# A change to a kernel

A Trainium2 kernel in raw Bass. Each change is traced through the code before it is run; then its result is given, and at the end why.

## The inputs

From the reference program:

~~~python
kernel_name = 'mk_seq_postln_d2_jaxref_r8_1ad02a'
~~~

The reference program's inputs, by name, type and shape:

~~~text
L0_attn_x: float32 [4, 512, 256]
L0_attn_Wq: float32 [256, 256]
L0_attn_Wk: float32 [256, 256]
L0_attn_Wv: float32 [256, 256]
L0_attn_Wo: float32 [256, 256]
L0_attn_Wb: float32 [256, 16]
L0_ffn_amp_w: float32 [256, 256]
L0_ffn_amp_b: float32 [256]
L0_ffn_ph_w: float32 [256, 256]
L0_ffn_ph_b: float32 [256]
L0_ffn_ent_w: float32 [2, 256, 1024]
L0_ffn_ent_b: float32 [2, 1024]
L0_ffn_ent_pw: float32 [2, 1024, 256]
L0_ffn_ent_pb: float32 [2, 256]
L0_ffn_path_w: float32 [2, 2, 256, 256]
L0_ffn_path_b: float32 [2, 2, 256]
L0_ffn_phase: float32 [2, 2, 256]
L0_ffn_ln3_g: float32 [2, 256]
L0_ffn_ln3_b: float32 [2, 256]
L0_ffn_ln4_g: float32 [2, 256]
L0_ffn_ln4_b: float32 [2, 256]
L1_attn_c_attn_w: float32 [288, 256]
L1_attn_c_attn_b: float32 [288]
L1_attn_c_proj_w: float32 [256, 256]
L1_attn_c_proj_b: float32 [256]
L1_ffn_Wg: float32 [256, 8]
L1_ffn_W: float32 [8, 256, 256]
L1_ffn_b: float32 [8, 256]
~~~

## The kernel

This version passes the check below. Parts that the changes do not touch are left out, as marked.

~~~python
import itertools
from contextlib import ExitStack
import numpy as np
import concourse.bass as bass
from concourse import mybir
ALU = mybir.AluOpType
ACT = mybir.ActivationFunctionType
AX = mybir.AxisListType
F32 = mybir.dt.float32
BF16 = mybir.dt.bfloat16
I32 = mybir.dt.int32
P = 128
B, N, D, H = 4, 512, 256, 16
HD = D // H
KD = D // P
R = 32
NT = N // R
G4 = 4
NG = NT // G4
# ... lines 20 to 25 left out
E = 8
# ... lines 27 to 32 left out
    def sem(name):
        held.append(nc.alloc_semaphore(prefix + name))
        return held[-1]
    return sem
def bcast(ap, dims):
    return bass.AP(tensor=ap.tensor, offset=ap.offset, ap=[list(ap.ap[0])] + [list(d) for d in dims])
def rows_bcast(dram, offset, n):
    return bass.AP(tensor=dram.tensor, offset=dram.offset + offset, ap=[[0, P], [1, n]])
# ... lines 41 to 53 left out
def heads_stored(eng, g, i):
    eng.wait_ge(g.q_st[i], 16 * NG // 2)
    eng.wait_ge(g.k_st[i], 16 * 4 * NG // 2)
def phase_qkv(nc, g):
    with ExitStack() as ctx:
        sb = lambda n, s, d=F32: ctx.enter_context(nc.sbuf_tensor(n, s, d))
        sem = semaphores(nc, ctx, "")
# ... lines 61 to 63 left out
        xT = sb("l0_xT", [P, G4, KD, P])
# ... lines 65 to 71 left out
        ld_x, ld_w, ld_i, ld_c = [sem(f"x_loaded{q}") for q in range(NG)], sem("w_loaded"), sem("identity_loaded"), sem("rope_loaded")
# ... lines 73 to 78 left out
        ps = g.ps
# ... lines 80 to 86 left out
        def _(sp):
# ... lines 88 to 90 left out
            sp.dma_start(g.idf[:, :], g.ident_d).then_inc(ld_i, 16)
# ... lines 92 to 98 left out
            for q in range(NG):
                if q == LAST:
                    sp.wait_ge(beta_ok, 2 * NG)
# ... lines 102 to 108 left out
        def _(act):
# ... lines 110 to 112 left out
            def transposed(c):
# ... lines 114 to 116 left out
                nc.scalar.copy(xT[:, c % G4, :, :], ps[:, c % 2, 0:KD * P].rearrange("p (k m) -> p k m", k=KD)).then_inc(xT_sb, 1)
            def rows(c):
# ... lines 119 to 121 left out
                nc.scalar.copy(qk[:, c % 8, :], ps[:, 2 + c % 2, :]).then_inc(qk_sb, 1)
            def k_operands(c):
                q, o = c // G4, c % G4 * R
                act.wait_ge(kT_ps, c + 1)
                nc.scalar.copy(g.KT[:, :, c, :], ps[:, 6, :].rearrange("p (g m) -> p g m", g=HG)).then_inc(kk_sb, 1)
                if q >= 2 and c % G4 == 0:
                    act.wait_ge(g.k_st[q % 2], 16 * 4 * (q // 2))
                nc.scalar.copy(QKT[q % 2][:, 4:8, :, o:o + R], ps[:, 6, :].rearrange("p (x b i) -> p x b i", x=4, b=B)).then_inc(kk_sb, 1)
            def exp(q):
                be = g.beta[:, q * G4:(q + 1) * G4, :]
                act.wait_ge(v_sb, (q + 1) * G4)
                nc.scalar.activation(be, be, ACT.Exp, scale=-1.0).then_inc(bexp, 1)
# ... lines 134 to 137 left out
            def k_rows(q):
                act.wait_ge(kn_ok, q + 1)
                nc.scalar.copy(g.VK[:, q * G4:(q + 1) * G4, :, HD:2 * HD], g.KBP[:, q * G4:(q + 1) * G4, :, 0:HD]).then_inc(kr_ok, 1)
# ... lines 141 to 155 left out
            act.wait_ge(kk_sb, 2 * G4 * NG)
# ... lines 157 to 166 left out
        def key_rows(eng, engine, q):
# ... lines 168 to 171 left out
            engine.tensor_tensor(g.KBP[:, gs, :, 0:HD], kv, bcast(ss[:, :, :], [[H, G4], [1, H], [0, HD]]), ALU.mult).then_inc(kn_ok, 1)
            eng.wait_ge(kn_ok, q + 1)
            eng.wait_ge(beta_ok, 2 * q + 2)
            engine.tensor_tensor(g.KBP[:, gs, :, HD:2 * HD], g.KBP[:, gs, :, 0:HD], bcast(g.beta[:, gs, :], [[H, G4], [1, H], [0, HD]]), ALU.mult).then_inc(kb_ok, 1)
        @block.vector
        def _(dve):
# ... lines 178 to 205 left out
            def beta_steps(q):
                be = g.beta[:, q * G4:(q + 1) * G4, :]
                dve.wait_ge(bexp, q + 1)
                nc.vector.tensor_scalar(be, be, 0.5, 0.5, ALU.mult, ALU.add).then_inc(beta_ok, 1)
                dve.wait_ge(beta_ok, 2 * q + 1)
                nc.vector.reciprocal(be, be).then_inc(beta_ok, 1)
            def keys(q):
# ... lines 213 to 217 left out
                nc.vector.reciprocal(ss[:, :, :], ss[:, :, :]).then_inc(rs_ok, 1)
# ... lines 219 to 311 left out
    ps = g.ps
# ... lines 313 to 315 left out
        sb = lambda n, s, d=F32: both.enter_context(nc.sbuf_tensor(n, s, d))
# ... lines 317 to 326 left out
def delta_blocks(nc, g, ps, UW, VC, IS, eye, own):
    with ExitStack() as ctx:
        sb = lambda n, s, d=F32: ctx.enter_context(nc.sbuf_tensor(n, s, d))
        sem = semaphores(nc, ctx, "")
# ... lines 331 to 385 left out
        def _(pe):
# ... lines 387 to 404 left out
            def columns():
                pe.wait_ge(g.early_ld, 16 * len(VECS))
                nc.tensor.transpose(bank("cols")[:, 0:NVEC], g.vec_rows[0:NVEC, :], g.idf[0:NVEC, 0:NVEC]).then_inc(e_ps, 1)
# ... lines 408 to 415 left out
            def ent_products(l):
                pe.wait_ge(e_ok, E_AT[f"T{l}_3"] + 1)
                for m in range(KD):
# ... lines 419 to 421 left out
                    nc.tensor.matmul(o[:, m * P:(m + 1) * P], g.idf[:, :], g.idf[:, :], start=False, stop=True).then_inc(e_ps, 1)
# ... lines 423 to 451 left out
        def _(dve):
# ... lines 453 to 459 left out
            for x in range(2):
                dve.wait_ge(l_ok[x], 16 * 2 * B)
                for j in range(0, CH, 4):
                    lj = L[:, x, j:j + 4, :, j + 1:]
                    nc.vector.tensor_tensor(lj, lj, bcast(bl[:, j:j + 4, H2 * x:H2 * x + H2], [[H, 4], [1, H2], [0, CH - 1 - j]]), ALU.mult).then_inc(la_ok, 1)
# ... lines 465 to 483 left out
        def _(act):
            for u in range(2 * NP):
# ... lines 486 to 488 left out
                for b in range(2, B):
                    diagonal(nc.scalar.copy, u, b).then_inc(at_ok[1], 1)
            def taken(step, dst, n):
                act.wait_ge(e_ps, E_AT[step] + 1)
                nc.scalar.copy(dst, e_bank(step)[:, 0:n]).then_inc(e_ok, 1)
# ... lines 494 to 508 left out
            for u in range(NP):
                act.wait_ge(uw_ps, u + 1)
                uw_rows(nc.scalar.copy, u).then_inc(uw_ok[1], 1)
# ... lines 512 to 515 left out
            for u in range(NP + 1, 2 * NP, 2):
                act.wait_ge(uw_ps, u + 1)
                uw_rows(nc.scalar.copy, u).then_inc(uw_ok[1], 1)
# ... lines 519 to 521 left out
        def _(pool):
# ... lines 523 to 537 left out
            for f in range(2):
                nc.gpsimd.tensor_copy(IS[:, f, :, :, :].rearrange("p q b e -> p (q b) e"), bcast(eye[:, :], [[0, 2 * B], [1, HD]])).then_inc(start_ok, 1)
# ... lines 540 to 571 left out
def delta_scan(nc, g, ps, UW, VA, VC, IS, eye, own, NV, NB2, OT):
    with ExitStack() as ctx:
        sem = semaphores(nc, ctx, "")
        mask_ld, ones_ok = sem("mask_loaded"), sem("ones_rows")
        g.maskq = g.forever.enter_context(nc.sbuf_tensor("mask_q_rows", [P, N], F32, side="right"))
        g.QS, g.KS = (g.ring.enter_context(nc.sbuf_tensor(n, [P, g.NS, HG, N], F32, side="right")) for n in ("q_heads", "kb_heads"))
# ... lines 578 to 580 left out
        side = lambda n, s, d=F32: g.ring.enter_context(nc.sbuf_tensor(f"l0_{n}", s, d, side="right"))
# ... lines 582 to 589 left out
        def _(pe):
            def ent_product(m, k):
                o = ent_psum(f"W1_{m}")
                nc.tensor.matmul(o[:, 0:D], g.ewT1[:, k, m * P:(m + 1) * P], g.epw[1][:, k, :], start=(k == 0), stop=False)
                if k == KF - 1:
                    nc.tensor.matmul(o[:, m * P:(m + 1) * P], g.idf[:, :], g.idf[:, :], start=False, stop=True).then_inc(g.e_ps, 1)
# ... lines 596 to 632 left out
        def _(dve):
# ... lines 634 to 639 left out
            for s in range(NB2):
# ... lines 641 to 643 left out
                for f in range(2):
# ... lines 645 to 647 left out
                    nc.vector.tensor_tensor(VA[:, s % NV, f, :, :, :, :].rearrange("p j q b e -> p j q (b e)"), ps[:, 4 * f:4 * f + 4, 0:2 * WB].rearrange("p j (q n) -> p j q n", q=2),
                                            bcast(own[:, s % 2, :], [[0, 4], [0, 2], [1, WB]]), ALU.mult).then_inc(vn_ok[f], 1)
# ... lines 650 to 652 left out
        def _(act):
            for m in range(KD):
                act.wait_ge(g.e_ps, E_AT[f"W1_{m}"] + 1)
                nc.scalar.copy(g.Wf2[:, 1, m, :], ent_psum(f"W1_{m}")[:, 0:D]).then_inc(g.e_ok, 1)
# ... lines 657 to 742 left out
        sb = lambda n, s, d=F32: ctx.enter_context(nc.sbuf_tensor(f"{name}_{n}", s, d))
# ... lines 744 to 758 left out
class Attention:
    def __init__(self, nc, g, ctx, name, OT, QT, KT, streamed, max_row, va, PT, QM, sb):
        sem = semaphores(nc, ctx, f"{name}_")
# ... lines 762 to 765 left out
        self.zero_ok, self.row_ps, self.row_ok = sem("max_rows_zeroed"), sem("score_rows_psum"), sem("score_rows_read")
# ... lines 767 to 778 left out
    def tensor(self, pe, beside_first_rows, rows_stored=None):
        def scoresT(G, u, i, part):
            b, gq, j = G // HG, G % HG, 2 * (u % 2) + i
            if part == 0:
                if SCORE_AT[G, u, i] >= 4:
                    pe.wait_ge(self.x_ok, SCORE_AT[G, u, i] - 3)
                if u == SCORE_ORDER[0] and i == 0:
                    pe.wait_ge(self.row_ok, ROW_AT[G, UNITS, 0] + 1)
# ... lines 787 to 793 left out
        def rows(G, u, i, part):
            b, gq, j = G // HG, G % HG, 2 * (u % 2) + i
            if part == 0:
                if ROW_AT[G, u, i] >= 4:
                    pe.wait_ge(self.row_ok, ROW_AT[G, u, i] - 3)
# ... lines 799 to 806 left out
        def maxT(G):
            pe.wait_ge(self.row_ok, max(ROW_AT[G, UNITS, 0] - 3, ROW_AT[G, ROW_SEQ[-1], 1] + 1))
# ... lines 809 to 826 left out
        def step(S, row):
            for part in range(2):
                for i in range(2):
                    for G, u in S:
                        if part < len(KEYS[u // 2]):
                            scoresT(G, u, i, part)
                    for G, u in row:
                        if part < len(ROWS[u]):
                            rows(G, u, i, part)
# ... lines 836 to 850 left out
    def vector(self, dve):
        dve.wait_ge(self.zero_ok, 1)
        for n, (G, u, i) in enumerate(ROW_AT):
            b, gq = G // HG, G % HG
            dve.wait_ge(self.row_ps, n + 1)
            if u < UNITS:
                c = SLOT * (2 * (u % 2) + i) + self.max_row
                for t, o in ROWS[u]:
                    w = (t + 1) * P
                    last = self.nc.vector.tensor_tensor_reduce(out=self.junk[:, n % 4, o:o + w], in0=self.g.ps[:, self.row_bank(G, u, i), o:o + w], in1=self.g.maskq[:, N - w:N], scale=-1.0,
                                                          scalar=3.0e38, op0=ALU.add, op1=ALU.min, accum_out=self.mx[:, G % 2, t, c:c + 1])
                last.then_inc(self.row_ok, 1)
            else:
                if G >= 2:
                    dve.wait_ge(self.e_ps, 2 * UNITS * (G - 1))
                self.nc.vector.tensor_tensor(self.QM[:, G % 2, :], self.QT(b, gq), self.g.ps[:, self.row_bank(G, UNITS, 0), :], ALU.add).then_inc(self.row_ok, 1)
    def scalar(self, act):
        for n, (G, u, i) in enumerate(SCORE_AT):
# ... lines 869 to 875 left out
            else:
                _, q0, q1 = PV_TURNS[i]
                act.wait_ge(self.pv_ok, len(PV_TURNS) * G + i + 1)
                self.nc.scalar.copy(self.OT[:, gq, q0 // R:q1 // R, R * b:R * b + R], self.g.ps[:, self.e_bank(G, UNITS, i), q0:q1].rearrange("p (c i) -> p c i", i=R)).then_inc(self.x_ok, 1)
# ... lines 880 to 888 left out
class LayerNorm:
    def __init__(self, nc, ctx, name, eps, ring=4):
        self.nc, self.ring = nc, ring
        sb = lambda n, s: ctx.enter_context(nc.sbuf_tensor(f"{name}_{n}", s, F32))
        sem = semaphores(nc, ctx, f"{name}_")
        self.eps = eps
        self.st, self.mv, self.sd, self.rs = sb("stats", [P, ring, 6]), sb("mean_var", [P, ring, 2]), sb("std", [P, ring, 1]), sb("rstd", [P, ring, 1])
        self.nm, self.nm_ok = sb("neg_mean_rstd", [P, ring, 1]), sem("neg_mean_rstd_ok")
        self.st_ok, self.mv_ok, self.sd_ok, self.rs_ok, self.y_ok = sem("stats_ok"), sem("mean_var_ok"), sem("std_ok"), sem("rstd_ok"), sem("normalized")
    def stats(self, dve, n, x):
        nc, s = self.nc, n % self.ring
        if n >= self.ring:
            dve.wait_ge(self.y_ok, n + 1 - self.ring)
        nc.vector.bn_stats(self.st[:, s, :], x).then_inc(self.st_ok, 1)
# ... lines 903 to 910 left out
    def rstd(self, dve, n):
        dve.wait_ge(self.sd_ok, n + 1)
        self.nc.vector.reciprocal(self.rs[:, n % self.ring, :], self.sd[:, n % self.ring, :]).then_inc(self.rs_ok, 1)
# ... lines 914 to 918 left out
    def apply_act(self, act, n, out, x):
        s = n % self.ring
        act.wait_ge(self.nm_ok, n + 1)
        self.nc.scalar.activation(out, x, ACT.Identity, scale=self.rs[:, s, :], bias=self.nm[:, s, :]).then_inc(self.y_ok, 1)
# ... lines 923 to 926 left out
def phase_out_proj(nc, g, OT):
    with ExitStack() as ctx:
        sb = lambda n, s, d=F32: ctx.enter_context(nc.sbuf_tensor(f"l1p_{n}", s, d))
        sem = semaphores(nc, ctx, "l1p_")
        ps = g.ps
        W, bias = g.cpT, g.cpb
        rec, on, onT = sb("inv_sum", [P, 2, H]), sb("heads", [P, 2, D]), sb("headsT", [P, 2, KD, P])
        o_ps, rec_ok, on_ok, t_ps, t_sb, y_ps, u_ok, b_ok = (sem("rows_psum"), sem("inv_sum_ok"), sem("heads_ok"), sem("headsT_psum"), sem("headsT_sbuf"),
                                                           sem("proj_psum"), sem("residual_added"), sem("bias_added"))
        zero, zero_ok = sb("zeros", [P, ZW]), sem("zeros_ok")
        gate_ld, x_ps, x_sb = sem("gate_loaded"), sem("xT_psum"), sem("xT_sbuf")
        ln = LayerNorm(nc, ctx, "l1p", g.eps[:, 0:1])
        block = ctx.enter_context(nc.Block())
        LAG = 7
        @block.sync
        def _(sp):
            sp.dma_start(g.Wg[:, :, :], g.d["L1_ffn_Wg"].rearrange("(k p) n -> p k n", p=P)).then_inc(gate_ld, 16)
            sp.wait_ge(zero_ok, 1)
# ... lines 945 to 951 stand in the diff
            sp.wait_ge(g.zero_st, 16 * NZERO)
        @block.tensor
        def _(pe):
            def rows(c):
                if c >= 2:
                    pe.wait_ge(on_ok, c - 1)
                for q in range(HG):
                    last = nc.tensor.transpose(ps[:, c % 2, q * P:(q + 1) * P], OT[:, q, c, :], g.idf[:, :])
                last.then_inc(o_ps, 1)
            def headsT(c):
# ... lines 962 to 964 left out
                for k in range(KD):
                    last = nc.tensor.transpose(ps[:, 2 + c % 2, k * P:(k + 1) * P], on[:, c % 2, k * P:(k + 1) * P], g.idf[:, :])
                last.then_inc(t_ps, 1)
            def project(c):
                pe.wait_ge(t_sb, c + 1)
                if c >= 2:
                    pe.wait_ge(u_ok, c - 1)
# ... lines 972 to 974 left out
            def xpose(c):
                pe.wait_ge(ln.y_ok, c + 1)
                if c:
                    pe.wait_ge(x_sb, c)
                for k in range(KD):
                    last = nc.tensor.transpose(ps[:, 6, k * P:(k + 1) * P], g.XR[:, c, k * P:(k + 1) * P], g.idf[:, :])
                last.then_inc(x_ps, 1)
            def logits(c):
# ... lines 983 to 985 left out
                for k in range(KD):
                    last = nc.tensor.matmul(ps[:, 7, c * E:(c + 1) * E], g.xTm[:, c, k, :], g.Wg[:, k, :], start=(k == 0), stop=(k == KD - 1))
# ... lines 988 to 1003 left out
        def _(dve):
            def heads(c):
# ... lines 1006 to 1009 left out
                nc.vector.reciprocal(rec[:, c % 2, :], v[:, :, HD]).then_inc(rec_ok, 1)
                dve.wait_ge(rec_ok, c + 1)
                nc.vector.tensor_tensor(on[:, c % 2, :].rearrange("p (h e) -> p h e", h=H), v[:, :, 0:HD],
                                        bcast(rec[:, c % 2, :], [[1, H], [0, HD]]), ALU.mult).then_inc(on_ok, 1)
            def residual(c):
                dve.wait_ge(y_ps, c + 1)
                dve.wait_ge(b_ok, c + 1)
                nc.vector.tensor_tensor(g.X[:, c, :], g.X[:, c, :], ps[:, 4 + c % 2, 0:D], ALU.add).then_inc(u_ok, 1)
            for c in range(NT + 4):
                if c < NT:
                    heads(c)
                if 4 <= c:
                    ln.rstd(dve, c - 4)
                if 2 <= c < NT + 2:
                    residual(c - 2)
                if 4 <= c:
                    ln.shift(dve, c - 4)
                if 2 <= c < NT + 2:
                    dve.wait_ge(u_ok, c - 1)
                    ln.stats(dve, c - 2, g.X[:, c - 2, :])
                    ln.mean_var(dve, c - 2)
        @block.scalar
        def _(act):
            for c in range(NT + LAG):
                if c < NT:
# ... lines 1035 to 1037 left out
                    nc.scalar.copy(onT[:, c % 2, :, :], ps[:, 2 + c % 2, 0:KD * P].rearrange("p (k m) -> p k m", k=KD)).then_inc(t_sb, 1)
# ... lines 1039 to 1042 left out
                if c >= LAG:
                    act.wait_ge(x_ps, c - LAG + 1)
                    nc.scalar.copy(g.xTm[:, c - LAG, :, :], ps[:, 6, 0:KD * P].rearrange("p (k m) -> p k m", k=KD)).then_inc(x_sb, 1)
# ... lines 1046 to 1065 left out
def load_vectors(sp, g):
    for n, w in VECS:
        v = g.d["L0_ffn_" + n]
        sp.dma_start(g.vec_rows[VEC0[n]:VEC0[n] + w, :], bass.AP(tensor=v.tensor, offset=v.offset, ap=[[P, w], [1, P]])).then_inc(g.early_ld, 16)
# ... lines 1070 to 1078 left out
def phase_proj_weights(nc, g, OT):
    with ExitStack() as ctx:
        sb = lambda n, s, d=F32: ctx.enter_context(nc.sbuf_tensor(f"l0p_{n}", s, d))
        sem = semaphores(nc, ctx, "l0p_")
        ps = g.ps
# ... lines 1084 to 1095 left out
        o_ps, rec_ok, on_ok, t_ps, t_sb, y_ps, u_ok = (sem("rows_psum"), sem("inv_sum_ok"), sem("heads_ok"), sem("headsT_psum"), sem("headsT_sbuf"), sem("proj_psum"), sem("residual_added"))
# ... lines 1097 to 1099 left out
        ln = LayerNorm(nc, ctx, "l0p", g.eps[:, 0:1])
# ... lines 1101 to 1116 left out
        def _(pe):
# ... lines 1118 to 1123 left out
            def project(c):
# ... lines 1125 to 1127 left out
                if c >= 2:
                    pe.wait_ge(u_ok, c - 1)
# ... lines 1130 to 1257 left out
        def _(dve):
            def heads(c):
# ... lines 1260 to 1263 left out
                nc.vector.reciprocal(rec[:, c % 2, :], hv[:, :, HD]).then_inc(rec_ok, 1)
                dve.wait_ge(rec_ok, c + 1)
                nc.vector.tensor_tensor(on[:, c % 2, :].rearrange("p (h e) -> p h e", h=H), hv[:, :, 0:HD], bcast(rec[:, c % 2, :], [[1, H], [0, HD]]), ALU.mult).then_inc(on_ok, 1)
            def tile(c):
                if 4 <= c:
                    ln.rstd(dve, c - 4)
                if 2 <= c < NT + 2:
# ... lines 1271 to 1273 left out
                    nc.vector.tensor_tensor(g.X[:, c - 2, :], g.X[:, c - 2, :], ps[:, 4 + c % 2, 0:D], ALU.add).then_inc(u_ok, 1)
# ... lines 1275 to 1278 left out
                if 2 <= c < NT + 2:
                    dve.wait_ge(u_ok, c - 1)
# ... lines 1281 to 1286 left out
            def step(ins):
                n[0] += 1
                ins.then_inc(mod_st, 1)
                dve.wait_ge(mod_st, n[0])
# ... lines 1291 to 1311 left out
            def path_weights(l):
                o = ready(f"mod{l}")
                dve.wait_ge(g.path_ld, 16 * 4)
                nc.vector.tensor_tensor(pw[:, l, 0, :, :], pw[:, l, 0, :, :], bcast(o[:, 0:D], [[0, KD], [1, D]]), ALU.mult).then_inc(path_st, 1)
                nc.vector.tensor_tensor(pw[:, l, 1, :, :], pw[:, l, 1, :, :], bcast(o[:, D:], [[0, KD], [1, D]]), ALU.mult).then_inc(free(f"mod{l}"), 1)
# ... lines 1317 to 1320 left out
                for k in range(KD):
                    wd = Wf[2 * l + 1][:, k, k * P:(k + 1) * P]
                    nc.vector.tensor_tensor(wd, wd, g.idf[:, :], ALU.add).then_inc(path_st, 1)
# ... lines 1324 to 1405 left out
        def _(act):
            def tile(c):
                if c < NT:
# ... lines 1409 to 1411 left out
                    nc.scalar.copy(onT[:, c % 2, :, :], ps[:, 2 + c % 2, 0:KD * P].rearrange("p (k m) -> p k m", k=KD)).then_inc(t_sb, 1)
# ... lines 1413 to 1419 left out
            def next_T(s, m):
                n = f"A{s}_{m}"
                nc.scalar.copy(A[s - 1][:, m, 0:D + s - 1], ready(n)[:, 0:D + s - 1]).then_inc(free(n), 1)
            def next_M(s):
                dst = g.M[:, :, (s - 1) * D:s * D] if s < 4 else g.M4[:, :, :]
                nc.scalar.copy(dst, ready(f"M{s}").rearrange("p (k n) -> p k n", k=KD)).then_inc(free(f"M{s}"), 1)
# ... lines 1426 to 1428 left out
            nc.scalar.copy(A[0][:, :, 0:D], ready("A1").rearrange("p (k n) -> p k n", k=KD)).then_inc(free("A1"), 1)
# ... lines 1430 to 1449 left out
            nc.scalar.copy(g.DR[:, :], ready("D4")[:, 0:D]).then_inc(free("D4"), 1)
# ... lines 1451 to 1458 left out
        def _(pool):
# ... lines 1460 to 1462 left out
            nc.gpsimd.tensor_tensor(cen[:, 0, :], cen[:, 0, :], g.idf[:, :], ALU.add).then_inc(const_ok, 1)
# ... lines 1464 to 1481 left out
def phase_ffn(nc, g):
    with ExitStack() as ctx:
        sb = lambda n, s, d=F32: ctx.enter_context(nc.sbuf_tensor(f"ffn_{n}", s, d))
        sem = semaphores(nc, ctx, f"ffn_")
        ps = g.ps
# ... lines 1487 to 1489 left out
        xT = sb("xT", [P, 4, KD, P])
# ... lines 1491 to 1496 left out
        m_ps, sq_ok, ie_ok, ch_ok, sr_ok = sem("products_psum"), sem("squares_summed"), sem("inner_products_sbuf"), [sem(f"deviation_sums{q}") for q in range(NG)], sem("deviation_roots")
        y_ps, y_sq, s4_ok, r4_ok, hz_ok, xb_ok, fx_ok = (sem("y_psum"), sem("y_squares"), sem("std4_ok"), sem("rstd4_ok"), sem("h_rows"), sem("x_plus_beta"), sem("x_plus_h"))
        ln = LayerNorm(nc, ctx, "ffnln", g.eps[:, 0:1])
# ... lines 1500 to 1508 left out
        def _(pe):
# ... lines 1510 to 1586 left out
            def l1_x(c):
                n = L1T + 5 + c
                pe.wait_ge(t_sb, n - 1)
                pe.wait_ge(ln.y_ok, c + 1)
# ... lines 1591 to 1602 left out
        def _(act):
            def l1_weights(j):
# ... lines 1605 to 1607 left out
                if j == 0:
                    act.wait_ge(h0_ok, NG)
                    act.wait_ge(w_pad, 1)
                if j < 2:
                    nc.scalar.copy(g.wq[:, :, 2 * j:2 * j + 2, :, 0:HD].rearrange("p k x j e -> p k (x j) e"), src.rearrange("p k (h e) -> p k h e", e=HD)).then_inc(t_sb, 1)
                elif j == 2:
                    nc.scalar.copy(g.wq[:, :, HG, :, 0:HD], bass.AP(tensor=src.tensor, offset=src.offset, ap=[list(src.ap[0]), [P, KD], [0, 4], [1, HD]]))
                    nc.scalar.copy(g.wq[:, :, HG, 0:2, V_ROW:V_ROW + HD // 2], src[:, :, HD:2 * HD].rearrange("p k (s e) -> p k s e", s=2)).then_inc(t_sb, 1)
                else:
                    nc.scalar.copy(g.cpT[:, :, (j - 3) * P:(j - 2) * P], src).then_inc(t_sb, 1)
            def l1_x(c):
                n = L1T + 5 + c
                act.wait_ge(t_ps, n + 1)
                nc.scalar.copy(g.xT1[:, :, :, c * R:(c + 1) * R], ps[:, n % 2, 0:KD * P].rearrange("p (k b i) -> p k b i", k=KD, b=B)).then_inc(t_sb, 1)
            def evac(kind, c):
                n = T_AT[kind, c]
                act.wait_ge(t_ps, n + 1)
                if kind == "s":
                    if c >= 2:
                        act.wait_ge(y_ps, 4 * (c - 1))
                    nc.scalar.copy(sT[:, c % 2, :], ps[:, n % 2, 0:P]).then_inc(t_sb, 1)
                else:
# ... lines 1630 to 1632 left out
                    nc.scalar.copy(dst, ps[:, n % 2, 0:KD * P].rearrange("p (k m) -> p k m", k=KD)).then_inc(t_sb, 1)
# ... lines 1634 to 1709 left out
        def _(dve):
# ... lines 1711 to 1736 left out
                def step(ins):
                    n[0] += 1
                    ins.then_inc(ch_ok[q], 1)
                    if n[0] not in (1, 5, 13, 14):
                        dve.wait_ge(ch_ok[q], n[0])
# ... lines 1742 to 1764 left out
            def last_rows(c):
                dve.wait_ge(s4_ok, c + 1)
                nc.vector.reciprocal(rs[:, c:c + 1], sd[:, c:c + 1]).then_inc(r4_ok, 1)
# ... lines 1768 to 1770 left out
                dve.wait_ge(xb_ok, c + 1)
# ... lines 1772 to 1807 left out
        def _(pool):
            for c in range(NT):
                pool.wait_ge(t_ps, T_AT["x", c] + 1)
                nc.gpsimd.tensor_tensor(g.X[:, c, :], g.X[:, c, :], g.gb_last[:, 1, :], ALU.add).then_inc(xb_ok, 1)
            pool.wait_ge(h0_ok, NG)
            nc.gpsimd.memset(g.wq[:, :, :, :, :], 0.0).then_inc(w_pad, 1)
V_ROW = HD + 1
def load_l1_qkv(sp, g):
# ... lines 1816 to 1821 left out
    cb = d["L1_attn_c_attn_b"]
    sp.dma_start(g.qk_bias[:, :], g.slot_one_d).then_inc(g.l1_ld, 16)
    sp.wait_ge(g.l1_ld, 16 * 5)
    for j in range(4):
        for x in range(HG + 1):
            o = HD * (4 * x + j) if x < HG else D
            sp.dma_start(g.qk_bias[SLOT * j:SLOT * j + HD, x:x + 1], bass.AP(tensor=cb.tensor, offset=o, ap=[[1, HD], [1, 1]])).then_inc(g.l1_ld, 16)
    for s in range(2):
        r = SLOT * s + V_ROW
        sp.dma_start(g.qk_bias[r:r + HD // 2, HG:HG + 1], bass.AP(tensor=cb.tensor, offset=D + HD + HD // 2 * s, ap=[[1, HD // 2], [1, 1]])).then_inc(g.l1_ld, 16)
    sp.dma_start(g.cpb[:, :], rows_bcast(d["L1_attn_c_proj_b"], 0, D)).then_inc(g.l1_ld, 16)
L1_LOADS = 5 + 4 * (HG + 1) + 3
def phase_l1_qkv(nc, g):
    with ExitStack() as ctx:
        sem = semaphores(nc, ctx, f"l1q_")
        ps = g.ps
        q_ps, q_sb, v_ps, v_ok, one = sem("qT_psum"), sem("qT_sbuf"), sem("v_psum"), sem("v_ok"), sem("ones")
# ... lines 1839 to 1841 left out
        def _(pe):
            def values(b):
# ... lines 1844 to 1846 left out
                for t in range(4):
                    last = nc.tensor.transpose(ps[:, 6 + b % 2, t * P:(t + 1) * P], g.KT1[:, b, t * P:(t + 1) * P], g.idf[:, :])
# ... lines 1849 to 1862 left out
                dst = g.QT1[:, x, b, :] if x < HG else g.KT1[:, b, :]
                nc.scalar.activation(dst, ps[:, 4 + u % 2, :], ACT.Identity, bias=g.qk_bias[:, x:x + 1]).then_inc(q_sb, 1)
        @block.vector
        def _(dve):
            nc.vector.memset(g.VA1[:, :, HD:2 * HD], 1.0).then_inc(one, 1)
            for b in range(B):
                dve.wait_ge(v_ps, b + 1)
# ... lines 1870 to 1876 stand in the diff
ROUTE = list(itertools.accumulate((0, NT, E * E, NTS, NT, P)))
def phase_moe(nc, g):
    with ExitStack() as ctx:
        sb = lambda n, s, d=F32: ctx.enter_context(nc.sbuf_tensor(f"moe_{n}", s, d))
        sem = semaphores(nc, ctx, f"moe_")
        ps = g.ps
        We, be, XR, rt = g.We, g.be, g.XR, g.route
        lim, below, tile_no, row_no, before = (rt[:, ROUTE[i]:ROUTE[i + 1]] for i in range(5))
        lg, pr, oh = sb("logits", [P, NT, E]), sb("exps", [P, NT, E]), sb("choice", [P, NT, E])
        mxl, sm, first = sb("max", [P, NT]), sb("sum", [P, NT]), sb("first_rank", [P, NT])
        run = sb("choices_so_far", [P, 2, NT, E])
        cm, tl, tm, st, en = (sb("over_limit", [P, E, NT]), sb("tiles", [P, E]), sb("tiles_below", [P, E, E]), sb("first_tile", [P, E]), sb("end_tile", [P, E]))
# ... lines 1889 to 1896 stand in the diff
        head_ok = sem("first_tiles_copied")
        or_ok, gt, ex_ok, id_ok, pre_ps, cnt_ps, slot_ok, expert_ok = (sem("order_ok"), sem("gate_steps"), sem("exps_ok"), sem("row_numbers"), sem("before_psum"), sem("count_psum"),
                                                                      sem("slots_ok"), sem("experts_ok"))
        sorted_st, x_ld = sem("rows_sorted"), [sem(f"sorted_loaded{i}") for i in range(len(LOADS))]
        t_ps, t_sb, y_ps, u_ok, row_ok = sem("sortedT_psum"), sem("sortedT_sbuf"), sem("expert_psum"), sem("residual_added"), sem("row_int_ok")
        out_st = g.out_stored
        ln = LayerNorm(nc, ctx, "moeln", g.eps[:, 0:1], 8)
# ... lines 1904 to 1906 left out
        def _(sp):
            sp.wait_ge(sorted_st, 16 * NT)
            for i, (t0, n) in enumerate(LOADS):
                if i % 2 == 0:
                    sp.dma_start(xs[:, t0:t0 + n, :], g.sorted_d[t0 * P:(t0 + n) * P].rearrange("(t p) n -> p t n", p=P)).then_inc(x_ld[i], 16)
# ... lines 1912 to 1914 left out
        def _(pe):
            pe.wait_ge(gt, 6)
            pe.wait_ge(g.route_ld, 16)
            nc.tensor.matmul(ps[:, 0, 0:NT * E], before, oh[:, :, :].rearrange("p c e -> p (c e)"), start=True, stop=False)
            pe.wait_ge(gt, 10)
            pe.wait_ge(head_ok, 4)
# ... lines 1921 to 1939 stand in the diff
            def sortedT(t):
                pe.wait_ge(x_ld[load_of[t]], 16)
                if t == 0:
                    pe.wait_ge(slot_ok, 1)
                if t >= 2:
                    pe.wait_ge(t_sb, t - 1)
                for k in range(KD):
                    last = nc.tensor.transpose(ps[:, 2 + t % 2, k * P:(k + 1) * P], xs[:, t, k * P:(k + 1) * P], g.idf[:, :])
                last.then_inc(t_ps, 1)
            def product(t):
# ... lines 1950 to 1958 stand in the diff
                if t + 1 < NTS:
                    sortedT(t + 1)
                product(t)
        @block.scalar
# ... lines 1963 to 1971 stand in the diff
                    act.dma_start(xs[:, t0:t0 + n, :], g.sorted_d[t0 * P:(t0 + n) * P].rearrange("(t p) n -> p t n", p=P)).then_inc(x_ld[i], 16)
            for t in range(NTS + 5):
                if t < NTS:
                    act.wait_ge(t_ps, t + 1)
                    if t >= 2:
                        act.wait_ge(y_ps, t - 1)
                    nc.scalar.copy(xT[:, t % 2, :, :], ps[:, 2 + t % 2, 0:KD * P].rearrange("p (k m) -> p k m", k=KD)).then_inc(t_sb, 1)
                if 2 <= t < NTS + 2:
                    ln.std(act, t - 2)
                if 5 <= t:
# ... lines 1982 to 2001 stand in the diff
                pool.wait_ge(ln.y_ok, t + 1)
                pool.wait_ge(row_ok, t + 1)
                nc.gpsimd.indirect_dma_start(out=g.out.rearrange("b n d -> (b n) d"), out_offset=bass.IndirectOffsetOnAxis(ap=row[:, t:t + 1], axis=0), in_=yo[:, t % 4, :], in_offset=None,
                                             bounds_check=B * N - 1, oob_is_err=False).then_inc(out_st[t % 4], 16)
        @block.vector
        def _(dve):
            per_tile = lambda t: bcast(t[:, :], [[1, NT], [0, E]])
            n = [0]
            def step(ins):
                n[0] += 1
                ins.then_inc(gt, 1)
                dve.wait_ge(gt, n[0])
            dve.wait_ge(g.logits_ps, 1)
            step(nc.vector.tensor_copy(lg[:, :, :], ps[:, 7, 0:NT * E].rearrange("p (c e) -> p c e", c=NT)))
            step(nc.vector.tensor_reduce(mxl[:, :], lg[:, :, :], AX.X, ALU.max))
            step(nc.vector.tensor_tensor(lg[:, :, :], lg[:, :, :], per_tile(mxl), ALU.subtract))
            dve.wait_ge(or_ok, E)
            step(nc.vector.scalar_tensor_tensor(out=oh[:, :, :], in0=lg[:, :, :], scalar=0.0, in1=bcast(order[:, :], [[0, NT], [1, E]]), op0=ALU.is_equal, op1=ALU.mult))
            step(nc.vector.tensor_reduce(first[:, :], oh[:, :, :], AX.X, ALU.max))
            step(nc.vector.tensor_tensor(oh[:, :, :], oh[:, :, :], per_tile(first), ALU.is_equal))
            was = oh
            for i in range(4):
                z, now = 1 << i, run[:, (i + 1) % 2, :, :]
                nc.vector.tensor_copy(now[:, 0:z, :], was[:, 0:z, :]).then_inc(head_ok, 1)
                step(nc.vector.tensor_tensor(now[:, z:, :], was[:, z:, :], was[:, 0:NT - z, :], ALU.add))
                dve.wait_ge(head_ok, i + 1)
# ... lines 2028 to 2035 stand in the diff
            step(nc.vector.tensor_reduce(tl[:, :], cm[:, :, :], AX.X, ALU.add))
            step(nc.vector.tensor_tensor(tm[:, :, :], bcast(tl[:, :], [[0, E], [1, E]]), below.rearrange("p (e x) -> p e x", e=E), ALU.mult))
            step(nc.vector.tensor_reduce(st[:, :], tm[:, :, :], AX.X, ALU.add))
            dve.wait_ge(pre_ps, 1)
            step(nc.vector.scalar_tensor_tensor(out=pf[:, :, :], in0=bcast(st[:, :], [[0, NT], [1, E]]), scalar=float(P), in1=ps[:, 0, 0:NT * E].rearrange("p (c e) -> p c e", c=NT),
                                                op0=ALU.mult, op1=ALU.add))
# ... lines 2042 to 2050 stand in the diff
            step(nc.vector.tensor_scalar(ef[:, :], ef[:, :], float(E - 1), None, ALU.min))
            nc.vector.tensor_copy(expert[:, :], ef[:, :]).then_inc(expert_ok, 1)
# ... lines 2053 to 2066 stand in the diff
                    ln.mean_var(dve, t)
def program(nc, g, upto=99):
    with ExitStack() as ctx:
        sb = lambda n, s, d=F32: ctx.enter_context(nc.sbuf_tensor(n, s, d))
        g.ps = ctx.enter_context(nc.psum_tensor("psum", [P, 8, 512], F32))
        g.out_stored = [ctx.enter_context(nc.semaphore(f"output_stored{i}")) for i in range(4)]
        g.X = sb("x_rows", [P, NT, D])
        g.idf = sb("identity", [P, P])
# ... lines 2075 to 2084 left out
        late = [0, KD * B * N]
# ... lines 2086 to 2092 left out
        with ExitStack() as c2:
            sb2 = lambda n, s, d=F32: c2.enter_context(nc.sbuf_tensor(n, s, d))
# ... lines 2095 to 2100 left out
            g.x_ld = ctx.enter_context(nc.semaphore("x_loaded_again"))
            g.vec_rows = sb2("vector_rows", [NVEC, P])
            with ExitStack() as c3:
                g.kt_or_probs = c3.enter_context(nc.sbuf_tensor("kT_or_probs", [P, 2 * 4 * PTW], F32))
# ... lines 2105 to 2111 left out
                g.Wf2, g.cols, g.ebias = (ctx.enter_context(nc.sbuf_tensor(n, s, F32, side="right")) for n, s in (("ent_products", [P, 2, KD, D]), ("vector_columns", [P, NVEC]), ("ent_bias", [P, 2, KD])))
# ... lines 2113 to 2115 left out
            g.ca, g.cp, g.cpb, g.qk_bias = (ctx.enter_context(nc.sbuf_tensor(n, s, F32, side="right")) for n, s in (("c_attn", [P, 3, D]), ("c_proj", [P, KD, D]), ("c_proj_b", [P, D]), ("qk_bias", [P, HG + 1])))
# ... lines 2117 to 2119 left out
            with ExitStack() as raw:
                g.pw = raw.enter_context(nc.sbuf_tensor("path_w", [P, 2, 2, KD, D], F32))
# ... lines 2122 to 2127 left out
        g.We, g.Wg = sb("expert_w", [P, KD, E, D]), sb("gate_w", [P, KD, E])
        g.route_ld, g.zero_st = ctx.enter_context(nc.semaphore("routing_consts_loaded")), ctx.enter_context(nc.semaphore("sorted_zeroed"))
        g.we_ld, g.logits_ps = ctx.enter_context(nc.semaphore("expert_weights_loaded")), ctx.enter_context(nc.semaphore("logits_psum"))
        g.xTm = g.rows32k[:, 0:NT * KD * P].rearrange("p (c k m) -> p c k m", c=NT, k=KD)
        with ExitStack() as c2:
            sb2 = lambda n, s, d=F32: c2.enter_context(nc.sbuf_tensor(n, s, d))
            OT = sb2("l1_heads_out", [P, HG, NT, P])
            with ExitStack() as c3:
                g.QT1 = c3.enter_context(nc.sbuf_tensor("l1_q_heads", [P, HG, B, N], F32, side="right"))
# ... lines 2137 to 2143 stand in the diff
        phase_moe(nc, g)
def consts():
    low = np.float32(-3e38)
    q, k = np.arange(P)[:, None], np.arange(P)[None, :]
    slot = np.arange(P)[:, None] % SLOT
    col, own = np.arange(HD)[None, :], np.arange(2 * B * HD)[None, :]
    inv = (1.0 / (np.float32(10000.0) ** (np.arange(0, HD, 2, dtype=np.float32) / np.float32(HD)))).astype(np.float32)
    th = (np.arange(N, dtype=np.float32)[:, None] * inv).astype(np.float32)
    cos, sin = np.cos(th), np.sin(th)
    lay = lambda a: np.ascontiguousarray(np.tile(a.reshape(NT, R, HD).transpose(1, 0, 2), (B, 1, 1)), dtype=np.float32)
    return {
        "ident": np.eye(P, dtype=np.float32),
        "maskq": np.concatenate([np.zeros((P, N - P), np.float32), np.where(k > q, low, np.float32(0))], 1),
        "chain": np.concatenate([np.where(slot == col, 1, 0), np.where(slot >= HD, -1, 0),
                                 np.where((q // R == own // HD % B) & (q % R // CH == own // (B * HD)), 1, 0)], 1).astype(np.float32),
        "route": np.concatenate([np.tile(P * np.arange(NT), (P, 1)), np.tile(np.tril(np.ones((E, E)), -1).reshape(1, -1), (P, 1)), np.tile(np.arange(NTS), (P, 1)),
                                 2 * B * N - (N * (q // R) + R * np.arange(NT)[None, :] + q % R), q < k], 1).astype(np.float32),
        "ones": np.ones((1, N), np.float32),
# ... lines 2162 to 2164 left out
_INS = ["L0_attn_x", "L0_attn_Wq", "L0_attn_Wk", "L0_attn_Wv", "L0_attn_Wo", "L0_attn_Wb", "L0_ffn_amp_w", "L0_ffn_amp_b",
        "L0_ffn_ph_w", "L0_ffn_ph_b", "L0_ffn_ent_w", "L0_ffn_ent_b", "L0_ffn_ent_pw", "L0_ffn_ent_pb", "L0_ffn_path_w",
        "L0_ffn_path_b", "L0_ffn_phase", "L0_ffn_ln3_g", "L0_ffn_ln3_b", "L0_ffn_ln4_g", "L0_ffn_ln4_b",
        "L1_attn_c_attn_w", "L1_attn_c_attn_b", "L1_attn_c_proj_w", "L1_attn_c_proj_b", "L1_ffn_Wg", "L1_ffn_W", "L1_ffn_b"]
def build(nc, arrays, upto=99):
# ... lines 2170 to 2173 left out
    g.ident_d, g.maskq_d, g.slot_one_d, g.chain_d, g.route_d, g.ones_d, g.cos_d, g.sin_d = (d[n] for n in ("ident", "maskq", "slot_one", "chain", "route", "ones", "cos", "sin"))
    g.out = nc.dram_tensor("out_0_dram", (B, N, D), F32, kind="ExternalOutput").ap()
    scratch = lambda n, s, t: nc.dram_tensor(n, s, t, kind="Internal").ap()
    g.heads_d = scratch("heads_scratch", (2, P, HG * B * N), F32)
    g.gram_d, g.inv_d = scratch("gram_scratch", (2, P, 2, NT * P), F32), scratch("inverse_scratch", (2, P, CH * P), F32)
    g.beta_d = scratch("beta_scratch", (P, NT * H), F32)
    g.sorted_d = scratch("sorted_scratch", (NTS * P, XW), F32)
# ... lines 2181 to 2190 left out
~~~

## The check

Each version is built for the chip and then run in the instruction-level simulator with its race detector on. The run must end, and the outputs must be finite and agree with the reference within bounds. A version can fail by a data race, a semaphore race, a deadlock, NaN or inf, wrong values, a read of memory that it has not written, or a refusal by the build. The simulator fills memory that was never written with NaN and refuses most reads of bytes that still belong to an earlier tile.

## Change 1, to the kernel above

~~~diff
--- before.py
+++ after.py
@@ -945,7 +945,7 @@
             for i in range(NZERO):
                 sp.dma_start(bass.AP(tensor=g.sorted_d.tensor, offset=g.sorted_d.offset + i * P * ZW, ap=[[ZW, P], [1, ZW]]), zero[:, :]).then_inc(g.zero_st, 16)
             sp.dma_start(g.route[:, :], g.route_d).then_inc(g.route_ld, 16)
-            sp.dma_start(g.be[:, :], g.d["L1_ffn_b"]).then_inc(g.we_ld, 16)
+            sp.dma_start(g.be[:, :, :].rearrange("p e n -> p (e n)"), bass.AP(tensor=g.d["L1_ffn_b"].tensor, offset=g.d["L1_ffn_b"].offset, ap=[[0, 1], [1, E * D]])).then_inc(g.we_ld, 16)
             for e in range(E):
                 sp.dma_start(g.We[:, :, e, :], g.d["L1_ffn_W"][e].rearrange("(k p) n -> p k n", p=P)).then_inc(g.we_ld, 16)
             sp.wait_ge(gate_ld, 16)
@@ -1870,7 +1870,7 @@
                 src = ps[:, 6 + b % 2, :].rearrange("p (t s e) -> p t s e", t=4, s=4)[:, :, 0:2, V_ROW:V_ROW + HD // 2]
                 nc.vector.tensor_copy(g.VA1[:, 4 * b:4 * b + 4, 0:HD].rearrange("p t (s e) -> p t s e", s=2), src).then_inc(v_ok, 1)
 NTS = NT + E - 1
-XW = 2 * D + 2
+XW = D + 2
 LOADS = [(t, 1) for t in range(4)] + [(t, 2) for t in range(4, 12, 2)] + [(12, 4), (16, 4), (20, 3)]
 NZERO, ZW = NTS, XW
 NFILL = 10
@@ -1889,8 +1889,7 @@
         pf, pos, slot = sb("slots", [P, NT, E]), sb("slot", [P, NT]), sb("slot_int", [P, NT], I32)
         te, expert = sb("tiles_past", [P, NTS, E]), sb("tile_expert", [P, NTS], I32)
         ef = sb("tile_expert_f", [P, NTS])
-        cb, cT = sb("combine", [P, NT, E]), sb("combineT", [E, NT, P])
-        ct_ps, ct_sb, b_ps, xb_ok = sem("combineT_psum"), sem("combineT_sbuf"), sem("bias_psum"), sem("bias_added")
+        most_sent = sem("most_rows_sent")
         order, ones = sb("order", [P, E]), sb("ones", [P, P])
         xs, row = sb("sorted_rows", [P, NTS, XW]), sb("row_int", [P, NTS], I32)
         xT, yo = sb("sorted_T", [P, 2, KD, P]), sb("out_rows", [P, 4, D])
@@ -1921,19 +1920,8 @@
             pe.wait_ge(or_ok, E + 1)
             nc.tensor.matmul(ps[:, 1, 0:E], ones[:, :], run[:, 0, NT - 1, :], start=True, stop=True).then_inc(cnt_ps, 1)
             nc.tensor.matmul(ps[:, 0, E:NT * E], ones[:, :], run[:, 0, 0:NT - 1, :].rearrange("p c e -> p (c e)"), start=False, stop=True).then_inc(pre_ps, 1)
-            pe.wait_ge(gt, 13)
             pe.wait_ge(g.we_ld, 16 * (1 + E))
-            for q in range(NG):
-                for j in range(G4):
-                    last = nc.tensor.transpose(ps[0:E, 2 + q, j * P:(j + 1) * P], cb[:, q * G4 + j, :], g.idf[:, :])
-                last.then_inc(ct_ps, 1)
-            for c in range(NT):
-                if c % G4 == 0:
-                    pe.wait_ge(ct_sb, c // G4 + 1)
-                if c >= 2:
-                    pe.wait_ge(xb_ok, c - 1)
-                nc.tensor.matmul(ps[:, 6 + c % 2, 0:D], cT[:, c, :], be[:, :], start=True, stop=True).then_inc(b_ps, 1)
-            pe.wait_ge(xb_ok, NT)
+            pe.wait_ge(most_sent, 1)
             for i in range(NFILL):
                 nc.tensor.matmul(ps[:, 6 + i % 2, :], g.idf[:, :], We[:, i % 2, 0:2, :].rearrange("p e n -> p (e n)"), start=True, stop=True)
             pe.wait_ge(expert_ok, 1)
@@ -1950,9 +1938,10 @@
                 e = pe.value_load(expert[0:1, t:t + 1], min_val=0, max_val=E - 1)
                 if t >= 2:
                     pe.wait_ge(u_ok, t - 1)
+                nc.tensor.matmul(ps[:, 4 + t % 2, 0:D], ones[0:1, :], be[:, bass.ds(e, 1), :].rearrange("p e n -> p (e n)"), start=True, stop=False)
                 pe.wait_ge(t_sb, t + 1)
                 for k in range(KD):
-                    last = nc.tensor.matmul(ps[:, 4 + t % 2, 0:D], xT[:, t % 2, k, :], We[:, k, bass.ds(e, 1), :].rearrange("p e n -> p (e n)"), start=(k == 0), stop=(k == KD - 1))
+                    last = nc.tensor.matmul(ps[:, 4 + t % 2, 0:D], xT[:, t % 2, k, :], We[:, k, bass.ds(e, 1), :].rearrange("p e n -> p (e n)"), start=False, stop=(k == KD - 1))
                 last.then_inc(y_ps, 1)
             sortedT(0)
             for t in range(NTS):
@@ -1963,9 +1952,6 @@
         def _(act):
             act.wait_ge(gt, 3)
             nc.scalar.activation(pr[:, :, :], lg[:, :, :], ACT.Exp).then_inc(ex_ok, 1)
-            for q in range(NG):
-                act.wait_ge(ct_ps, q + 1)
-                nc.scalar.copy(cT[:, q * G4:(q + 1) * G4, :], ps[0:E, 2 + q, :].rearrange("p (c m) -> p c m", c=G4)).then_inc(ct_sb, 1)
             act.wait_ge(sorted_st, 16 * NT)
             for i, (t0, n) in enumerate(LOADS):
                 if i % 2:
@@ -1982,20 +1968,21 @@
                     s = t - 5
                     if s >= 4:
                         act.wait_ge(out_st[s % 4], 16 * (s // 4))
-                    ln.apply_act(act, s, yo[:, s % 4, :], xs[:, s, D:2 * D])
+                    ln.apply_act(act, s, yo[:, s % 4, :], xs[:, s, 0:D])
         @block.gpsimd
         def _(pool):
             for e in range(E):
                 nc.gpsimd.memset(order[:, e:e + 1], float(E - e)).then_inc(or_ok, 1)
             nc.gpsimd.memset(ones[:, :], 1.0).then_inc(or_ok, 1)
             pool.wait_ge(g.route_ld, 16)
-            nc.gpsimd.tensor_copy(XR[:, :, 2 * D + 1], row_no).then_inc(id_ok, 1)
+            nc.gpsimd.tensor_copy(XR[:, :, D + 1], row_no).then_inc(id_ok, 1)
             pool.wait_ge(g.zero_st, 16 * NZERO)
             pool.wait_ge(gt, 12)
             pool.wait_ge(id_ok, 1)
             pool.wait_ge(slot_ok, 1)
             for c in range(NT):
-                pool.wait_ge(xb_ok, c + 1)
+                if c == NT - 4:
+                    nc.gpsimd.memset(order[:, 0:1], 0.0).then_inc(most_sent, 1)
                 nc.gpsimd.indirect_dma_start(out=g.sorted_d, out_offset=bass.IndirectOffsetOnAxis(ap=slot[:, c:c + 1], axis=0), in_=XR[:, c, :], in_offset=None,
                                              bounds_check=NTS * P - 1, oob_is_err=False).then_inc(sorted_st, 16)
             for t in range(NTS):
@@ -2028,8 +2015,7 @@
                 was = now
             dve.wait_ge(ex_ok, 1)
             step(nc.vector.tensor_reduce(sm[:, :], pr[:, :, :], AX.X, ALU.add))
-            step(nc.vector.reciprocal(XR[:, :, 2 * D], sm[:, :]))
-            step(nc.vector.tensor_tensor(cb[:, :, :], oh[:, :, :], bcast(XR[:, 0, 2 * D:2 * D + 1], [[XW, NT], [0, E]]), ALU.mult))
+            step(nc.vector.reciprocal(XR[:, :, D], sm[:, :]))
             dve.wait_ge(cnt_ps, 1)
             dve.wait_ge(g.route_ld, 16)
             step(nc.vector.tensor_tensor(cm[:, :, :], bcast(ps[:, 1, 0:E], [[1, E], [0, NT]]), bcast(lim, [[0, E], [1, NT]]), ALU.is_gt))
@@ -2042,9 +2028,6 @@
             step(nc.vector.tensor_tensor(pf[:, :, :], pf[:, :, :], oh[:, :, :], ALU.mult))
             step(nc.vector.tensor_reduce(pos[:, :], pf[:, :, :], AX.X, ALU.add))
             nc.vector.tensor_copy(slot[:, :], pos[:, :]).then_inc(slot_ok, 1)
-            for c in range(NT):
-                dve.wait_ge(b_ps, c + 1)
-                nc.vector.tensor_tensor(XR[:, c, D:2 * D], XR[:, c, 0:D], ps[:, 6 + c % 2, 0:D], ALU.add).then_inc(xb_ok, 1)
             step(nc.vector.tensor_tensor(en[:, :], st[:, :], tl[:, :], ALU.add))
             step(nc.vector.tensor_tensor(te[:, :, :], bcast(tile_no, [[1, NTS], [0, E]]), bcast(en[:, :], [[0, NTS], [1, E]]), ALU.is_ge))
             step(nc.vector.tensor_reduce(ef[:, :], te[:, :, :], AX.X, ALU.add))
@@ -2053,14 +2036,14 @@
             for t in range(NTS + 3):
                 if t < NTS:
                     dve.wait_ge(x_ld[load_of[t]], 16)
-                    nc.vector.tensor_scalar(row[:, t:t + 1], xs[:, t, 2 * D + 1:2 * D + 2], -1.0, float(2 * B * N), ALU.mult, ALU.add).then_inc(row_ok, 1)
+                    nc.vector.tensor_scalar(row[:, t:t + 1], xs[:, t, D + 1:D + 2], -1.0, float(2 * B * N), ALU.mult, ALU.add).then_inc(row_ok, 1)
                     dve.wait_ge(y_ps, t + 1)
-                    nc.vector.scalar_tensor_tensor(out=xs[:, t, D:2 * D], in0=ps[:, 4 + t % 2, 0:D], scalar=xs[:, t, 2 * D:2 * D + 1], in1=xs[:, t, D:2 * D], op0=ALU.mult, op1=ALU.add).then_inc(u_ok, 1)
+                    nc.vector.scalar_tensor_tensor(out=xs[:, t, 0:D], in0=ps[:, 4 + t % 2, 0:D], scalar=xs[:, t, D:D + 1], in1=xs[:, t, 0:D], op0=ALU.mult, op1=ALU.add).then_inc(u_ok, 1)
                 if 3 <= t:
                     ln.rstd(dve, t - 3)
                 if t < NTS:
                     dve.wait_ge(u_ok, t + 1)
-                    ln.stats(dve, t, xs[:, t, D:2 * D])
+                    ln.stats(dve, t, xs[:, t, 0:D])
                 if 3 <= t:
                     ln.shift(dve, t - 3)
                 if t < NTS:
@@ -2137,7 +2120,7 @@
                 g.KT1 = c3.enter_context(nc.sbuf_tensor("l1_k_heads", [P, B, N], F32, side="right"))
                 phase_l1_qkv(nc, g)
                 phase_attention(nc, g, "l1", OT, lambda b, gq: g.QT1[:, gq, b, :], lambda b, gq: g.KT1[:, b, :], False, HD, lambda b, kb, h: g.VA1[:, 4 * b + kb, :])
-            g.XR, g.route, g.be = (ctx.enter_context(nc.sbuf_tensor(n, s, F32, side="right")) for n, s in (("rows_and_choice", [P, NT, XW]), ("routing_consts", [P, ROUTE[-1]]), ("expert_b", [E, D])))
+            g.XR, g.route, g.be = (ctx.enter_context(nc.sbuf_tensor(n, s, F32, side="right")) for n, s in (("rows_and_choice", [P, NT, XW]), ("routing_consts", [P, ROUTE[-1]]), ("expert_b", [1, E, D])))
             phase_out_proj(nc, g, OT)
             if upto <= 5:
                 return
~~~

### Trace

1. The diff, hunk by hunk.
- `phase_out_proj`, sync: the `g.be` load goes from [E, D] to one partition of E*D values; `we_ld` is unchanged at 16.
- `XW` goes from 514 to 258. It shapes `XR`, `xs`, `sorted_d` and, through `ZW`, `zero`.
- `phase_moe` allocations: `cb`, `cT` and the semaphores `ct_ps, ct_sb, b_ps, xb_ok` leave; `most_sent` arrives.
- PE: the `cb` transposes (banks 2..5) and the bias matmuls (banks 6/7) leave; the wait before the fillers becomes `most_sent`. `product` gets a K=1 bias matmul into bank 4 + t%2 with `start=True`, and the k matmuls take `start=False`.
- ACT: the `cT` copies leave; `apply_act` reads `xs[:, s, 0:D]`.
- Pool: the row number goes to column D+1, `xb_ok` waits leave, and a memset of `order[:, 0:1]` at c = NT-4 increments `most_sent`.
- DVE: the reciprocal goes to column D, the `cb` step and bias adds leave, and the tile loop uses columns 0:D, D, D+1.
- `program`: `expert_b` becomes [1, E, D].

2. The `be` load. The destination `g.be[:, :, :].rearrange("p e n -> p (e n)")` is [1, 2048], and the source `[[0, 1], [1, E * D]]` is also 1 x 2048, contiguous. Partition comes from dim 0 and the run stays in its row. Row e of the bias lies at e*256. The increments are 16 for this load and 8 * 16 for `We`, and PE still has `pe.wait_ge(g.we_ld, 16 * (1 + E))` = 144, the full total. No partial count is relied on. Shape and wait agree.

3. Row layout. Columns 0:256 hold x, 256 the inverse sum, 257 the row number; the width is 258. Is any column of a sorted row unwritten? Columns 0:D come from the previous phase; its `xpose` reads exactly `g.XR[:, c, k * P:(k + 1) * P]` after `ln.y_ok`. Column D is `nc.vector.reciprocal(XR[:, :, D], sm[:, :])`, and D+1 is the Pool `tensor_copy` under `id_ok`. The scatter source `XR[:, c, :]` is 258 wide and `sorted_d` is (NTS*P, XW). The zero fill writes `ZW` = 258 per row with row pitch `ZW`, for i = 0..22, which is 23*128 rows: all of `sorted_d`. Every element read back by `xs` loads has a writer.

4. Counts on `gt`. Steps: copy 1, max 2, subtract 3, choice 4, first 5, equal 6, four prefix steps 7 to 10, sum 11, reciprocal 12. The removed `cb` was 13 and its only printed waiter, `pe.wait_ge(gt, 13)`, leaves with it. ACT waits 3, PE 6 and 10, Pool 12. Each still names the same producer. Since `step` waits on `n[0]` after each increment, the later renumbering from 13 onward is self-consistent.

5. Do the Pool scatters start too early without `xb_ok`? The first is preceded by `zero_st`, `gt` 12, `id_ok` 1 and `slot_ok` 1. `gt` 12 covers column D, `id_ok` covers D+1, `slot_ok` covers `slot`, and `zero_st` covers the DRAM zeros. Columns 0:D were finished in the earlier block. The DVE no longer writes `XR` after step 12, so nothing overwrites a row while it is sent. The trips c = 0, 8, 15 meet the same conditions. Closed.

6. The new memset of `order[:, 0:1]`. Could it overwrite what DVE reads? The only printed reader is step 4, and Pool has waited for `gt` 12, so that read is complete. The earlier write of the same bytes was counted by DVE's `or_ok` E before step 4, so the two Pool writes are ordered through it as well. It writes SBUF, not PSUM, and uses its own semaphore, so `or_ok` still totals E+1 for PE's wait. At c = 12 `most_sent` reaches 1 exactly once.

7. Is there a cycle through `most_sent`? PE issues `cnt_ps` and `pre_ps` before the wait. DVE needs those for `cm` and `pf`, then produces `slot_ok`; Pool needs `slot_ok`, then reaches c = 12. DVE goes on to `expert_ok` without PE. `we_ld` and `zero_st` come from the earlier phase's sync queue. PE then runs ten fillers, meets `expert_ok`, and goes to `sortedT(0)`, which needs `x_ld[0]`, from SP after `sorted_st` 256, from Pool. No edge returns to PE's fillers. Closed by the two PE products standing ahead of the wait.

8. The fillers in banks 6 and 7. Bank 7 held the logits; DVE's step 1 read them, and PE waited `gt` 6 before anything here. Bank 6 was read by ACT in the previous block under `x_sb`. No printed DVE or ACT line in `phase_moe` reads either bank after step 1. Removal of the bias adds removes the only competing readers. `We` is covered by `we_ld`.

9. The bias matmul. `ones[0:1, :]` is [1, 128] and `be[:, bass.ds(e, 1), :]` flattens to [1, 256], both starting at partition 0; the output is [128, 256] fp32, 1 KiB inside one bank. `ones` was awaited by `or_ok` E+1 before `cnt_ps`. Register indexing matches the existing `We` form with e in 0..7.
 Is the bank free? For t = 0 and 1, banks 4 and 5 have no printed user in this phase any more. For t = 2, `pe.wait_ge(u_ok, 1)` stands above the new matmul, so DVE's read of tile 0 is complete; at t = 22 it waits 21, tile 20 on the same bank. The placement before `t_sb` does not matter, since it reads no `xT`.

10. Accumulation flags. Per the Trainium skill's PSUM page, a first matmul clears the written bits of its bank and overwrites; matmuls without that flag add where bits are set. The bias matmul sets all 256 columns over 128 partitions, and k = 0, 1 add to them. `sortedT(t + 1)` is issued before `product(t)` and targets banks 2/3, so no other start falls in the group's bank. The result is xW + b.

11. In-place residual. Does DVE write `xs[:, t, 0:D]` while PE still transposes it? The transposes of t feed `t_ps` t+1, ACT's copy feeds `t_sb` t+1, product waits on that, and `y_ps` t+1 releases DVE. The read is therefore complete. Input and output of the `scalar_tensor_tensor` are the same elements, with one PSUM tensor and one SBUF tensor plus a pointer scalar at column D, outside the written range. Then `dve.wait_ge(u_ok, t + 1)` precedes `ln.stats`, and `apply_act` waits `nm_ok`, which lies after the statistics.

12. Values. Formerly x + p*b + p*(xW); now x + p*(xW + b), equal but for rounding. A padding row has x = 0, p = 0 and row mark 0: the result is 0 * b + 0, finite, and its row index is 4096, beyond `bounds_check` 2047, so it is skipped as before.

13. The emptied banks 2..5 and ACT. `sortedT(0)` keeps `slot_ok`; bank 2/3 reuse keeps `t_sb`. ACT passes from `ex_ok` to `sorted_st`, with no leftover use of a deleted name on the printed lines. Space: `XR` loses 16384 bytes per partition while `be` gains 7168; `xs` loses 23552 more, and `cT` and `cb` vanish. Usage falls.

14. Weighing. No fault stands. The riskiest new access is DVE's in-place write over the rows that PE transposes; `dve.wait_ge(y_ps, t + 1)` closes it through `t_sb`. Next is the bias matmul's start on a reused bank, closed by `pe.wait_ge(u_ok, t - 1)` standing above it. The remaining uncertainty lies in the left-out lines and in the builder's handling of the extra register-indexed operand. The forecast is a pass.

Verdict before the run: it passes the check (chance of passing: 88 in 100).

### Result

The version passed the check.

## Why change 1 passed

A near version failed with a semaphore race:

~~~text
SemaphoreRace: PE (I-13234) waits for semaphore $135 moe_rows_sorted >= 208, which can be met by Pool (I-14200) (incremented it to 16), Pool (I-14203) (incremented it to 32), Pool (I-14206) (incremented it to 48), Pool (I-14209) (incremented it to 64), Pool (I-14212) (incremented it to 80), Pool (I-14215) (incremented it to 96), Pool (I-14218) (incremented it to 112), Pool (I-14221) (incremented it to 128), Pool (I-14224) (incremented it to 144), Pool (I-14227) (incremented it to 160), Pool (I-14230) (incremented it to 176), Pool (I-14233) (incremented it to 192), Pool (I-14236) (incremented it to 208) and also by Pool (I-14209) (incremented it to 64), Pool (I-14212) (incremented it to 80),  [cut]
~~~

From that version to this one:

~~~diff
--- before.py
+++ after.py
@@ -1890,4 +1890,5 @@
         te, expert = sb("tiles_past", [P, NTS, E]), sb("tile_expert", [P, NTS], I32)
         ef = sb("tile_expert_f", [P, NTS])
+        most_sent = sem("most_rows_sent")
         order, ones = sb("order", [P, E]), sb("ones", [P, P])
         xs, row = sb("sorted_rows", [P, NTS, XW]), sb("row_int", [P, NTS], I32)
@@ -1921,5 +1922,5 @@
             nc.tensor.matmul(ps[:, 0, E:NT * E], ones[:, :], run[:, 0, 0:NT - 1, :].rearrange("p c e -> p (c e)"), start=False, stop=True).then_inc(pre_ps, 1)
             pe.wait_ge(g.we_ld, 16 * (1 + E))
-            pe.wait_ge(sorted_st, 16 * (NT - 3))
+            pe.wait_ge(most_sent, 1)
             for i in range(NFILL):
                 nc.tensor.matmul(ps[:, 6 + i % 2, :], g.idf[:, :], We[:, i % 2, 0:2, :].rearrange("p e n -> p (e n)"), start=True, stop=True)
@@ -1981,4 +1982,6 @@
             pool.wait_ge(slot_ok, 1)
             for c in range(NT):
+                if c == NT - 4:
+                    nc.gpsimd.memset(order[:, 0:1], 0.0).then_inc(most_sent, 1)
                 nc.gpsimd.indirect_dma_start(out=g.sorted_d, out_offset=bass.IndirectOffsetOnAxis(ap=slot[:, c:c + 1], axis=0), in_=XR[:, c, :], in_offset=None,
                                              bounds_check=NTS * P - 1, oob_is_err=False).then_inc(sorted_st, 16)
~~~

The easiest place to break is the PE wait that holds the filler matmuls back until most rows are sent. The near version used `pe.wait_ge(sorted_st, 16 * (NT - 3))`, which is 208. All sixteen scatters increment `sorted_st` by 16, to a total of 256, and no printed wait stands between them. The message says 208 can be met by I-14200 through I-14236, thirteen scatters, and also by a set that includes I-14209 and I-14212; the rest of that second set is cut off.

The rule comes from the message and agrees with the Trainium skill's DMA page: transfers in flight finish independently, so a partial count on a shared semaphore does not say which have landed.

This version waits on `most_sent`, which has one increment, from the memset at `c == NT - 4`, so only one instruction can meet 1. It shows only that Pool got past issuing twelve scatters, not that they landed. That is enough, because the fillers read `g.idf` and `We`. The sorted rows are guarded by the full total, `sp.wait_ge(sorted_st, 16 * NT)` and the same wait on ACT, and then by `x_ld`. The memset's overwrite of `order` is safe because Pool has waited for `gt` 12, after DVE's only printed read of it, which is step 4.

On a chip. No chip run of this version is shown, and a pass in the simulator leaves that open.

The trace in hindsight. The forecast was right. Steps 6 and 7 decided it: `most_sent` "reaches 1 exactly once", and no cycle passes through it. Missing was the reason for a separate semaphore; step 14 ranked the in-place row write and the bias matmul above this wait. Recounted: 144 on `we_ld`, `gt` 12, 256 on `sorted_st`, row index 4096 against 2047, and 16384, 7168 and 23552 bytes. Step 3, for columns 0:D, and step 8, for bank 6, lean partly on lines left out. The pass settles, for the simulator, step 14's doubt about the register-indexed bias operand and the unseen lines.

To carry over. When a change paces an engine by the progress of several DMAs in flight on one semaphore, check whether its wait is a partial count; a separate semaphore with a single compute increment avoids that race but proves issue only and does not guard the data, which here still waits for the full total.
